# A change to a kernel

A Trainium2 kernel in raw Bass. Each change is traced through the code before it is run; then its result is given, and at the end why.

## The inputs

From the reference program:

~~~python
kernel_name = 'mk_macaron_d1_jaxref_r4_be4fd2'
~~~

The reference program's inputs, by name, type and shape:

~~~text
L0_attn_x: float32 [2, 4096, 256]
L0_attn_Wq: float32 [256, 256]
L0_attn_Wk: float32 [256, 256]
L0_attn_Wv: float32 [256, 256]
L0_attn_Wb: float32 [256, 4]
L0_attn_conv_q_w: float32 [256, 1, 4]
L0_attn_conv_k_w: float32 [256, 1, 4]
L0_attn_conv_v_w: float32 [256, 1, 4]
L0_attn_rms_w: float32 [64]
L0_attn_Wo: float32 [256, 256]
L0_ffn_gate_w: float32 [256, 8]
L0_ffn_w1: float32 [8, 256, 128]
L0_ffn_w2: float32 [8, 128, 256]
L0_ffn_w3: float32 [8, 256, 128]
~~~

## The kernel

This version passes the check below. Parts that the changes do not touch are left out, as marked.

~~~python
from contextlib import ExitStack
import concourse.bass as bass
from concourse import mybir
P = 128
B, L, DM = 2, 4096, 256
NT = B * L // P
KC = DM // P
E, HF = 8, 128
TPB = 4
TB = TPB * P
H, D, KW = 4, 64, 4
PR = H // 2
NB = NT // TPB
GB = 8
NG = NT // GB
PAIRS = E * (E - 1) // 2
TS = 2
# ... lines 18 to 20 left out
ROW = DM + 5
# ... lines 22 to 31 left out
def wait(eng, sem, value):
    if not (isinstance(value, int) and value <= 0):
        eng.wait_ge(sem, value)
def pass_by(eng, passed):
    eng.sem_inc(passed, 1)
def blocks_of(eng, body, count):
    body(0, 0, 0)
    body(0, 1, 1)
    with eng.Fori(1, count // 2 - 1) as i:
# ... lines 41 to 44 left out
class Kept:
    def __init__(self, ctx, nc):
        def sb(n, shape, dt=F32):
            return ctx.enter_context(nc.sbuf_tensor(n, shape, dt))
# ... lines 49 to 54 left out
        self.ident = sb("ident", [P, P])
# ... lines 56 to 60 left out
        self.ws = sb("ws", [P, E, 2, 3, DM], F32R)
        self.stage = self.raw_w[:, 0:E * 3 * DM].rearrange("p (e q d) -> p e q d", e=E, q=3)
        self.table = Table(sb)
    def semaphore(self, n):
# ... lines 65 to 70 left out
class Table:
# ... lines 72 to 110 left out
    def work_out(self, dve, ends, ident, step, recorded):
        count, count_i, tiles, change, record = self.count, self.count_i, self.tiles, self.change, self.record
        n = PAIRS + 1
        dve.tensor_tensor(count[:], ends[:, 1:n], self.first_row[:], ALU.subtract).then_inc(step, 1)
# ... lines 115 to 118 left out
        dve.tensor_tensor(change[:, 3], ends[:, 1:n + 1], ends[:, 0:n], ALU.subtract).then_inc(step, 1)
# ... lines 120 to 143 left out
        dve.tensor_tensor(self.again[:], self.start[:], record[:, 2:3], ALU.subtract).then_inc(step, 1)
        dve.wait_ge(step, 16)
        dve.tensor_scalar(self.spread[:], ident[:], self.again[:, 0:1], 1.0, ALU.mult, ALU.mult).then_inc(recorded, 1)
    def turn(self, pe, place, room, ident, ones, recorded, turned):
        pe.wait_ge(recorded, 1)
        for r in range(3):
            last = pe.transpose(place[0:1, r * P:(r + 1) * P], self.record[:, r:r + 1], ident[:])
# ... lines 151 to 165 left out
def load_experts(sp, stage, fresh, loaded):
    for q in range(KC):
        for h, w in enumerate((fresh.w1, fresh.w3)):
            sp.dma_start(stage[:, :, q, h * HF:(h + 1) * HF],
                         w.rearrange("e (c p) h -> c p e h", p=P)[q]).then_inc(loaded, 16)
    sp.dma_start(stage[:, :, 2, :], fresh.w2.rearrange("e h d -> h e d")).then_inc(loaded, 16)
# ... lines 172 to 176 left out
def ffn(nc, name, src, rows, sums, kept, fresh, first_stage):
    ctx = ExitStack()
    with ctx:
        def sb(n, shape, dt=F32):
            return ctx.enter_context(nc.sbuf_tensor(f"{name}_{n}", shape, dt))
        def sem(n):
            return kept.semaphore(f"{name}_{n}")
        def sems(n, k):
            return [sem(f"{n}{j}") for j in range(k)]
        ident = kept.ident
        ws, raw_w, stage, tab, table = kept.ws, kept.raw_w, kept.stage, kept.tab, kept.table
        rank, codes = kept.rank, kept.codes
        gws = sb("gws", [P, KC, E])
        before = sb("before", [P, P])
# ... lines 191 to 193 left out
        xb = sb("xb", [P, 4, GB, ROW])
# ... lines 195 to 225 left out
        flat = xb[:].rearrange("p k j d -> p (k j d)")
# ... lines 227 to 232 left out
        to = sb("to", [P, NW, TS], I32)
        sil = sb("sil", [P, TS, 2, HF])
# ... lines 235 to 237 left out
        if first_stage:
# ... lines 239 to 241 left out
            attention_sets = [(kept.wqkv[:, 0, :, j], kept.wqkv[:, 1, :, j], astage[:, j]) for j in range(3)] + \
                [(kept.wbs[:, 0], kept.wbs[:, 1], bstage[:])]
        def pt(n, shape):
            return ctx.enter_context(nc.psum_tensor(f"{name}_{n}", shape, F32))
        both = pt("both", [P, 2, KC, TB])
        quiet = pt("quiet", [P, 512])
        pos = pt("pos", [P, 512])
        yb = pt("yb", [P, TPB, DM])
        tr = [yb[:, 2 - 2 * k:4 - 2 * k].rearrange("p q (j t) -> p q j t", j=TS) for k in range(2)]
        hp = [both[:, k].rearrange("p c t -> p (c t)").rearrange("p (j e d) -> p j e d", j=TS, e=2) for k in range(2)]
        ht, y = quiet, pos
        lg = yb[:].rearrange("p j (s d) -> p (j s) d", s=2)
        COPIES = P // E
        x_loaded = sems("x_loaded", 4)
        x_first, goal_made, first_loaded, xs_first = sem("x_first"), sem("goal_made"), sems("first_loaded", TS), sem("xs_first")
        consts, cleared, coded, id_set = sem("consts"), sem("cleared"), sem("coded"), sem("id_set")
        g_loaded, w_loaded, w_hi, w_lo = (sem(n) for n in ("g_loaded", "w_loaded", "w_hi", "w_lo"))
        stats_part, stats_ready, std_ready, rstd_part, rstd_ready, colsum_done, colsum_ready, norm_part = (sem(n) for n in (
            "stats_part", "stats_ready", "std_ready", "rstd_part", "rstd_ready", "colsum_done", "colsum_ready", "norm_part"))
        xT_done, xT_ready, lg_done, lg_read = (sem(n) for n in ("xT_done", "xT_ready", "lg_done", "lg_read"))
        pick, mask_ready, exp_ready, pos_done = (sem(n) for n in ("pick", "mask_ready", "exp_ready", "pos_done"))
        scl_part, scl_ready, row_part, row_made = (sem(n) for n in ("scl_part", "scl_ready", "row_part", "row_made"))
        scattered = sems("scattered", 4)
        tab_step, tab_recorded, tab_turned, tab_ready, filled = (sem(n) for n in (
            "tab_step", "tab_recorded", "tab_turned", "tab_ready", "filled"))
        row_loaded, stored, xs_ready = sems("row_loaded", NW), sems("stored", NW), sem("xs_ready")
        xs_vector = sem("xs_vector")
        (to_ready, tr_done, xhi_ready, xlo_ready, up_done, sil_ready, hid_ready, hT_done, hhi_ready, hlo_ready,
         down_done, y_ready) = (sem(n) for n in (
             "to_ready", "tr_done", "xhi_ready", "xlo_ready", "up_done", "sil_ready", "hid_ready", "hT_done",
             "hhi_ready", "hlo_ready", "down_done", "y_ready"))
        if first_stage:
            attn_loaded, attn_scaled, attn_hi, attn_lo = (sem(n) for n in (
                "attn_loaded", "attn_scaled", "attn_hi", "attn_lo"))
        NORM, PICK, ROWS, MADE = 4, 14, 5, 3
        CONSTS = 8 + Table.MADE
        TERMS = [(0, 0), (0, 1), (1, 0)]
        ATTN = 20
        x_v = src.rearrange("(n j p) d -> n p j d", j=GB, p=P)
        block = ctx.enter_context(nc.Block(no_gpsimd_drain=True))
        def wait_x(eng, m, h):
            if m == 0 and h == 0:
                eng.wait_ge(x_first, 16)
            elif m > 0 or h == 1:
                eng.wait_ge(x_loaded[m % 4], 16 * (m // 4 + 1))
        def wait_rows(eng, k):
            if k == 0:
                for j in range(TS):
                    eng.wait_ge(first_loaded[j], 16)
            else:
                eng.wait_ge(row_loaded[k % NW], 16 * TS * (k // NW + (k % NW > 0)))
        def wait_scattered(eng):
            for b in range(4):
                eng.wait_ge(scattered[b], 16 * GB * (NG // 4))
        def registers(a, b, engine, most):
            _, got = nc.values_load_multi_w_load_instructions(
                tab[0:1, a:b], engines=[engine], min_val=0, max_val=most,
                skip_runtime_bounds_check_because="the table holds experts' numbers, and rows of the lists")
            return got
        @block.sync
        def _(sp):
            def load_x(m):
                wait(sp, scattered[m % 4], 16 * GB * (m // 4))
                sp.dma_start(xb[:, m % 4, :, 0:DM], x_v[m]).then_inc(x_loaded[m % 4], 16)
            def load_rows(k):
                if k >= NW:
                    sp.wait_ge(stored[k % NW], 16 * TS * (k // NW))
                places = registers(2 * P + TS * k, 2 * P + TS * (k + 1), mybir.EngineType.SP, NROWS - P)
                for j, r in enumerate(places):
                    sp.dma_start(xw[k % NW][:, j], rows[bass.ds(r, P)])\
                      .then_inc(row_loaded[k % NW] if k > 0 else first_loaded[j], 16)
            def load_attention_weights():
                for j, w in enumerate((fresh.wk, fresh.wv, fresh.wq, fresh.wo)):
                    sp.dma_start(astage[:, j], w.rearrange("(c p) n -> p c n", p=P)).then_inc(attn_loaded, 16)
                sp.dma_start(bstage[:], fresh.wb.rearrange("(c p) n -> p c n", p=P)).then_inc(attn_loaded, 16)
                for j, w in enumerate((fresh.ck, fresh.cv, fresh.cq)):
                    sp.dma_start(kept.taps[:, j], w.rearrange("(r p) o k -> p r (o k)", p=P)).then_inc(attn_loaded, 16)
# ... lines 319 to 321 left out
            if first_stage:
                sp.dma_start(xb[:, 0, 0:TPB, 0:DM], x_v[0, :, 0:TPB]).then_inc(x_first, 16)
                sp.dma_start(xb[:, 0, TPB:, 0:DM], x_v[0, :, TPB:]).then_inc(x_loaded[0], 16)
                for m in range(1, 4):
                    load_x(m)
            if first_stage:
                load_experts(sp, stage, fresh, w_loaded)
                sp.wait_ge(consts, CONSTS)
                for m in range(4, NG):
# ... lines 331 to 335 left out
            for k in range(NST):
                load_rows(k)
                if first_stage and k == ATTN - 8:
                    sp.wait_ge(w_lo, E)
# ... lines 340 to 343 left out
        def _(pe):
            def turn_tokens(m, h):
                wait_x(pe, m, h)
                wait(pe, xT_ready, 2 * (m - 1) + h + 1)
                for j in range(TPB):
                    for q in range(KC):
                        last = pe.transpose(both[:, h, q, j * P:(j + 1) * P],
                                            xb[:, m % 4, TPB * h + j, q * P:(q + 1) * P], ident[:])
# ... lines 352 to 381 left out
            def stay_awake(count):
                for _ in range(count):
                    pe.matmul(quiet[:, 0:P], ident[:], ident[:], start=True, stop=True, skip_group_check=True)
            def turn_rows(k):
                if k == 1:
                    pe.wait_ge(xs_vector, 1)
                elif k > 1:
                    pe.wait_ge(xs_ready, k - 1)
                wait(pe, xhi_ready, k - 1)
                wait(pe, xlo_ready, k - 1)
                for j in range(TS):
                    if k == 0:
                        pe.wait_ge(xs_first, j + 1)
                    for q in range(KC):
                        last = pe.transpose(tr[k % 2][:, q, j], xs[:, k % 2, j, q * P:(q + 1) * P], ident[:])
                last.then_inc(tr_done, 1)
            def up(k, experts):
# ... lines 399 to 405 stand in the diff
                        for t, (a, b) in enumerate(TERMS):
                            for q in range(KC):
                                last = pe.matmul(hp[k % 2][:, j, e], (xhi, xlo)[b][:, k % 2, q, j * P:(j + 1) * P],
                                                 ws[:, bass.ds(experts[2 * j + e], 1), a, q].rearrange("p o d -> p (o d)"),
                                                 start=(e == 0 and t == 0 and q == 0), stop=(t == 2 and q == KC - 1),
                                                 skip_group_check=True)
                last.then_inc(up_done, 1)
            def turn_hidden(k):
                pe.wait_ge(hid_ready, k + 1)
                wait(pe, hhi_ready, k)
                wait(pe, hlo_ready, k)
                for j in range(TS):
                    for e in range(2):
                        n = 2 * j + e
                        last = pe.transpose(ht[:, n * P:(n + 1) * P], hid[:, k % 2, j, e], ident[:])
                last.then_inc(hT_done, 1)
            def down(k, experts):
# ... lines 423 to 425 left out
                for j in range(TS):
                    for e in range(2):
                        n = 2 * j + e
                        for t, (a, b) in enumerate(TERMS):
                            last = pe.matmul(y[:, j * DM:(j + 1) * DM], (hhi, hlo)[b][:, k % 2, n * P:(n + 1) * P],
                                             ws[:, bass.ds(experts[n], 1), a, 2].rearrange("p o d -> p (o d)"),
                                             start=(n == 0 and t == 0), stop=(e == 1 and t == 2), skip_group_check=True)
                last.then_inc(down_done, 1)
            if first_stage:
                pe.wait_ge(id_set, 2)
                for h in range(2):
                    turn_tokens(0, h)
                pe.wait_ge(g_loaded, 16)
                for h in range(2):
                    logits(0, h)
                column_sums()
                for m in range(NG):
                    if m + 1 < NG:
                        for h in range(2):
                            turn_tokens(m + 1, h)
                        stay_awake(8)
                    positions(m)
                    if m + 1 < NG:
                        for h in range(2):
                            logits(m + 1, h)
                pe.wait_ge(lg_read, NG)
                table.turn(pe, pos, yb[:, 2, 0:P], ident, ones, tab_recorded, tab_turned)
                stay_awake(28)
# ... lines 454 to 461 stand in the diff
            for k in range(NST):
                experts.append(registers(2 * TS * k, 2 * TS * (k + 1), mybir.EngineType.PE, E - 1))
                up(k, experts[k])
                if k + 2 < NST:
                    turn_rows(k + 2)
                if k >= 1:
                    turn_hidden(k - 1)
                if k >= 2:
                    down(k - 2, experts[k - 2])
            turn_hidden(NST - 1)
            for k in range(NST - 2, NST):
                down(k, experts[k])
        @block.vector
        def _(dve):
            def ln_stats(m):
                wait(dve, stats_ready, m)
                wait(dve, row_made, MADE * (m - 3))
                for j in range(GB):
                    if j % TPB == 0:
                        wait_x(dve, m, j // TPB)
                    dve.bn_stats(stats[:, j, :], xb[:, m % 4, j, 0:DM]).then_inc(stats_part, 1)
# ... lines 483 to 491 left out
            def rstd(m):
                return xb[:, m % 4, :, DM + 1]
            def shift(m):
                return xb[:, m % 4, :, DM + 2]
# ... lines 496 to 523 left out
            def choose(m):
# ... lines 525 to 529 left out
                dve.tensor_tensor(lsub[:, :, 0:E], normed_lg[:], over(lmax[:]), ALU.subtract).then_inc(pick, 1)
# ... lines 531 to 568 left out
            def row_ends(m):
# ... lines 570 to 575 left out
                dve.tensor_tensor(ordered[:], order[:], scl[:, 0:1].broadcast_to([P, 2, GB]), ALU.mult).then_inc(row_made, 1)
                dve.wait_ge(row_made, n + 2)
                dve.tensor_tensor(xb[:, m % 4, :, DM + 3:], ordered[:].rearrange("p e j -> p j e"),
                                  over(scl[:, 1], 2), ALU.max).then_inc(row_made, 1)
            def places(m):
                n = ROWS * m
                dve.wait_ge(pos_done, m + 1)
                dve.tensor_tensor(row[:], pos[:, 0:GB * PAIRS].rearrange("p (j e) -> p j e", e=PAIRS),
                                  nextrow[:, m % 2, 1:PAIRS + 1].unsqueeze(1).broadcast_to([P, GB, PAIRS]), ALU.add)\
                   .then_inc(row_part, 1)
                dve.tensor_tensor(nextrow[:, (m + 1) % 2, 1:PAIRS + 1], nextrow[:, m % 2, 1:PAIRS + 1],
                                  pos[:, GB * PAIRS:(GB + 1) * PAIRS], ALU.add).then_inc(row_part, 1)
                dve.wait_ge(row_part, n + 2)
                dve.tensor_tensor(chosen[:], choice, row[:], ALU.mult).then_inc(row_part, 1)
                dve.wait_ge(row_part, n + 3)
                dve.tensor_reduce(slot[:], chosen[:], AX.X, ALU.add).then_inc(row_part, 1)
                dve.wait_ge(row_part, n + 4)
# ... lines 593 to 600 stand in the diff
                wait(dve, stored[k % NW], 16 * TS * (k // NW))
                if k == 0 and first_stage:
                    dve.wait_ge(tab_ready, 3)
                dve.scalar_tensor_tensor(to[:, k % NW], table.late[:, TS * k:TS * (k + 1)], float(B * L),
                                         xw[k % NW][:, :, DM], ALU.mult, ALU.add).then_inc(to_ready, 1)
            def vector_scaled(k):
                wait_rows(dve, k)
                if first_stage:
                    wait_scattered(dve)
                for j in range(TS):
                    row = xw[k % NW][:, j]
                    last = dve.tensor_scalar(xs[:, k % 2, j], row[:, 0:DM], row[:, DM + 1:DM + 2], row[:, DM + 2:DM + 3],
                                             ALU.mult, ALU.add)
                last.then_inc(xs_vector, 1)
            def low_part(k):
                dve.wait_ge(xhi_ready, k + 1)
                wait(dve, up_done, k - 1)
                dve.tensor_tensor(xlo[:, k % 2], tr[k % 2].rearrange("p q j t -> p q (j t)"), xhi[:, k % 2].bitcast(F32),
                                  ALU.subtract).then_inc(xlo_ready, 1)
            def hidden(k):
                wait(dve, hT_done, k - 1)
                for j in range(TS):
                    dve.wait_ge(sil_ready, TS * k + j + 1)
                    for e in range(2):
                        last = dve.scalar_tensor_tensor(hid[:, k % 2, j, e], hp[k % 2][:, j, e, HF:],
                                                        xw[k % NW][:, j, DM + 3 + e:DM + 4 + e], sil[:, j, e],
                                                        ALU.mult, ALU.mult)
                last.then_inc(hid_ready, 1)
            def low_hidden(k):
                dve.wait_ge(hhi_ready, k + 1)
                wait(dve, down_done, k - 1)
                dve.tensor_tensor(hlo[:, k % 2], ht[:], hhi[:, k % 2].bitcast(F32), ALU.subtract).then_inc(hlo_ready, 1)
# ... lines 633 to 637 left out
            def split_attention_weights(k):
                if k == ATTN:
                    dve.wait_ge(attn_loaded, 16 * 10)
                    dve.tensor_scalar(kept.wos[:], astage[:, 3], rms2[:, 0:1], float(D) ** 0.5, ALU.mult, ALU.mult)\
                       .then_inc(attn_scaled, 1)
                else:
                    dve.wait_ge(attn_hi, k - ATTN)
                    hi, lo, raw = attention_sets[k - ATTN - 1]
                    dve.tensor_tensor(lo, raw, hi.bitcast(F32), ALU.subtract).then_inc(attn_lo, 1)
            if first_stage:
# ... lines 648 to 656 left out
                for m in range(2):
                    ln_stats(m)
                dve.wait_ge(cleared, 10)
                dve.wait_ge(coded, 2 * E - 1)
                dve.wait_ge(consts, CONSTS)
                column_sums_out()
                rstds(0)
                for m in range(NG):
                    norm_products(m)
                    choose(m)
                    scores(m)
                    row_ends(m)
                    if m + 1 < NG:
                        rstds(m + 1)
                    places(m)
                    if m + 2 < NG:
                        ln_stats(m + 2)
# ... lines 674 to 681 stand in the diff
            goals(1)
            low_part(1)
            for k in range(NST):
                hidden(k)
                if k + 2 < NST:
                    low_part(k + 2)
                if k >= 2:
                    results(k - 2)
                if k >= 1:
                    low_hidden(k - 1)
                if k + 2 < NST:
                    goals(k + 2)
                if first_stage and ATTN <= k < ATTN + 5:
                    split_attention_weights(k)
            low_hidden(NST - 1)
            for k in range(NST - 2, NST):
                results(k)
        @block.scalar
        def _(act):
# ... lines 701 to 707 left out
            def goals_in(m):
                if m == 0:
                    act.wait_ge(consts, CONSTS)
                act.activation(xb[:, m % 4, :, DM], goal[:, GB * m:GB * (m + 1)], ACT.Copy).then_inc(goal_made, 1)
# ... lines 712 to 715 left out
            def split_high(e):
                if e == 0:
                    act.wait_ge(w_loaded, 16 * 5)
                act.activation(ws[:, e, 0], stage[:, e], ACT.Copy).then_inc(w_hi, 1)
            def scaled(k):
                if k > 0:
                    wait_rows(act, k)
                if k == 0 and first_stage:
# ... lines 724 to 739 left out
            def silu(k):
                act.wait_ge(up_done, k + 1)
                wait(act, hid_ready, k)
                for j in range(TS):
                    for e in range(2):
                        last = act.activation(sil[:, j, e], hp[k % 2][:, j, e, 0:HF], ACT.Silu,
# ... lines 746 to 756 left out
            if first_stage:
                act.dma_start(gws[:], fresh.gate_w.rearrange("(c p) e -> p c e", p=P)).then_inc(g_loaded, 16)
                for h in range(2):
                    turned(0, h)
                goals_in(0)
                stds(0)
                for m in range(NG):
                    if m + 1 < NG:
                        turned(m + 1, 0)
                        if m == 0:
                            stds(1)
                    exps(m)
                    if m + 1 < NG:
                        turned(m + 1, 1)
                        goals_in(m + 1)
                    if m > 0:
                        split_high(m - 1)
# ... lines 774 to 779 stand in the diff
            scaled(2)
            for k in range(NST):
                silu(k)
                if k + 2 < NST:
                    high_part(k + 2)
                if k >= 1:
                    high_hidden(k - 1)
                if k + 3 < NST:
                    scaled(k + 3)
                if first_stage and ATTN < k < ATTN + 5:
                    round_attention_weights(k)
            high_hidden(NST - 1)
        @block.gpsimd
        def _(pool):
            def scatter(m):
                pool.wait_ge(row_part, ROWS * (m + 1))
                pool.wait_ge(row_made, MADE * (m + 1))
                pool.wait_ge(goal_made, m + 1)
                for j in range(GB):
                    pool.indirect_dma_start(
                        out=rows, out_offset=bass.IndirectOffsetOnAxis(ap=slots[:, m % 2, j:j + 1], axis=0),
                        in_=xb[:, m % 4, j, :], in_offset=None).then_inc(scattered[m % 4], 16)
            def put(k):
                pool.wait_ge(to_ready, k + 1)
                pool.wait_ge(y_ready, k + 1)
                for j in range(TS):
                    if k + 3 < NST:
                        if j == 0:
                            pool.wait_ge(up_done, k + 4)
                        else:
                            pool.wait_ge(down_done, k + 2)
                    pool.indirect_dma_start(
                        out=sums, out_offset=bass.IndirectOffsetOnAxis(ap=to[:, k % NW, j:j + 1], axis=0),
                        in_=xw[k % NW][:, j, 0:DM], in_offset=None,
                        bounds_check=B * L - 1, oob_is_err=False).then_inc(stored[k % NW], 16)
            if first_stage:
                pool.memset(ident[:], 0.0).then_inc(id_set, 1)
                pool.wait_ge(id_set, 1)
                pool.affine_select(out=ident[:], in_=ident[:], compare_op=ALU.not_equal, fill=1.0, base=0,
                                   pattern=[[-1, P]], channel_multiplier=1).then_inc(id_set, 1)
                pool.memset(eps[:], EPS).then_inc(consts, 1)
                pool.memset(before[:], 1.0).then_inc(consts, 1)
# ... lines 822 to 832 left out
            if first_stage:
                for m in range(NG):
# ... lines 835 to 837 left out
def attention(nc, name, src, dst, rows, n_dram, i_dram, kept, fresh):
    ctx = ExitStack()
    NS = L // P
# ... lines 841 to 844 left out
    with ctx:
        def sb(n, shape, dt=F32):
            return ctx.enter_context(nc.sbuf_tensor(f"{name}_{n}", shape, dt))
        def sem(n):
            return kept.semaphore(f"{name}_{n}")
        def sems(n, k):
            return [sem(f"{n}{j}") for j in range(k)]
        wqkv, wbs, wos, taps, ident = kept.wqkv, kept.wbs, kept.wos, kept.taps, kept.ident
# ... lines 853 to 869 left out
        raw_w = kept.raw_w
# ... lines 871 to 874 left out
        wsf = kept.ws[:].rearrange("p e k q d -> p (e k q d)").bitcast(F32)
# ... lines 876 to 906 left out
        on = sb("on", [P, 2, DM])
# ... lines 908 to 911 left out
        before = sb("before", [P, P])
        ones = sb("ones", [P, P])
        rank, codes = kept.rank, kept.codes
# ... lines 915 to 947 left out
        def pt(n, shape):
            return ctx.enter_context(nc.psum_tensor(f"{name}_{n}", shape, F32))
        fr = pt("fr", [P, 3, 512])
# ... lines 951 to 953 left out
        mask_step, masks, zeroed = (sem(n) for n in ("mask_step", "masks", "zeroed"))
        x_loaded = sems("x_loaded", 2)
        (stats_part, stats_ready, rstd_part, factors_ready, nmr_ready, xn_ready, xT_done, xhi_ready, xlo_ready, qkv_done,
         beta_done, hist_ready, raw_ready, tap0_ready, conv_step, bth_ready, bT_done, beta_ready, silu_ready,
         turned, sq_ready, ss_ready, ktok_ready, kn_ready, rk_ready, cc_ready, vtok_ready, vn_ready) = (sem(n) for n in (
# ... lines 959 to 962 left out
        gram_done = sem("gram_done")
        nn_ready, gram_read = sem("nn_ready"), sem("gram_read")
        tu_whole = sems("tu_whole", 2)
        diagonal = sem("diagonal")
        tx_done, tx_ready, u64_done = (sem(n) for n in ("tx_done", "tx_ready", "u64_done"))
        blocks_out, blocks_in, lower_ready, solve_step, inv_out, i16_ready, rest_ready = (sem(n) for n in (
            "blocks_out", "blocks_in", "lower_ready", "solve_step", "inv_out", "i16_ready", "rest_ready"))
        (t16_done, odd16_ready, x16_done, x16_ready, u16_done, r32_first, r32_ready, t32_done, x32_done, i32_ready, x32_ready,
         u32_done, tu_part, tu_ready) = (sem(n) for n in (
             "t16_done", "odd16_ready", "x16_done", "x16_ready", "u16_done", "r32_first", "r32_ready", "t32_done", "x32_done",
             "i32_ready", "x32_ready", "u32_done", "tu_part", "tu_ready"))
        ks_done, r_ready, mid_done, mid_ready, ds_done, s_ready = (
            sems(n, 2) for n in ("ks_done", "r_ready", "mid_done", "mid_ready", "ds_done", "s_ready"))
        osum_ready = sem("osum_ready")
        (o_done, osq_ready, oms_ready, on_ready, oT_done, oT_ready, y_done,
         y_read, res_loaded, stored) = (sem(n) for n in (
             "o_done", "osq_ready", "oms_ready", "on_ready", "oT_done", "oT_ready",
             "y_done", "y_read", "res_loaded", "stored"))
# ... lines 981 to 987 stand in the diff
                             "grstd_ready", "gnorm_part", "gpick", "gmask_ready", "gexp_ready", "gscl_part",
                             "gscl_ready", "gpos_done", "grow_part", "grow_made"))
        xg_loaded, gscattered = sems("xg_loaded", GB // 2), sems("gscattered", 3)
        block = ctx.enter_context(nc.Block(no_gpsimd_drain=True))
        x_v = src.rearrange("(s n p) d -> n p s d", s=2, p=P)
        x2_v = dst.rearrange("(s n c p) d -> n c p s d", s=2, c=4, p=P)
        o_v = dst.rearrange("(s n p) d -> n p s d", s=2, p=P)
        TERMS = [(0, 0), (0, 1), (1, 0)]
        SOLVE = 2 * SB - 4
        ZEROED = 8
        OUT = 5
        NORM, PICK, ROWS, MADE = 4, 14, 5, 5
        LAST = NS // 4 - 1
        SIZES = (3, 2, 3)
        def part_of(j):
            return 0 if j < 3 else 1 if j < 5 else 2
        def counts_of(n):
            a, b = GB * PAIRS, (GB + 1) * PAIRS
            place = fr[:, 0] if n >= LAST - 1 else sc[:, 1, DM:]
# ... lines 1007 to 1010 left out
        def steps_of(eng, body):
# ... lines 1012 to 1020 left out
            for i in range(2, NS // 4 - 1):
                for c in range(4):
                    go(i, c, True, True, True, True, True, True)
            for c in range(4):
                go(NS // 4 - 1, c, c < 1, c < 2, c < 3, True, True, True)
            go(NS // 4, 0, False, False, False, False, True, True)
            for c in range(1, 4):
                go(NS // 4, c, False, False, False, False, False, True)
        @block.sync
        def _(sp):
            def hold(sem, value):
                wait(sp, sem, value)
# ... lines 1033 to 1051 left out
            def load_step(n, c):
                hold(stored, 16 * (4 * n + c + 1))
                for k in sorted({part_of(2 * c), part_of(2 * c + 1)}):
                    hold(gscattered[k], 16 * SIZES[k] * n)
                sp.dma_start(xg[:, 2 * c:2 * c + 2, 0:DM], x2_v[n, c]).then_inc(xg_loaded[c], 16)
            def load_weights():
                hold(sq_ready, NS)
                for h in range(2):
                    hold(mid_done[h], NS)
                load_experts(sp, kept.stage, fresh, w_loaded)
# ... lines 1062 to 1085 left out
            def body(f, g, t, s, u, v):
# ... lines 1087 to 1089 left out
                if s:
                    load_residual(s)
                    if s[0] == NS - 1:
# ... lines 1093 to 1103 left out
            hold(stored, 16 * NS)
            sp.wait_ge(tab_ready, 2)
            for k in range(3):
                hold(gscattered[k], 16 * SIZES[k] * (NS // 4))
        @block.tensor
        def _(pe):
            def keep_busy(out, count):
                for _ in range(count):
                    pe.matmul(out, ident[:], ident[:], start=True, stop=True, skip_group_check=True)
            def fill(f):
                m = f[0]
                pe.wait_ge(raw_ready, 3 * m + 2)
                keep_busy(fr[:, 2, 0:P], 4)
            def x_turn(f):
                m = f[0]
                wait(pe, vtok_ready, m)
                keep_busy(fr[:, 0, 0:P], 3)
                pe.wait_ge(xn_ready, m + 1)
                for q in range(KC):
                    for s in range(2):
                        last = pe.transpose(fr[:, 0, (2 * q + s) * P:(2 * q + s + 1) * P],
                                            xn[:, s, q * P:(q + 1) * P], ident[:])
# ... lines 1126 to 1132 left out
            def qkv(f, j):
# ... lines 1134 to 1141 left out
                for r in range(PR):
                    last = project(fr[:, (2, 0, 1)[j], r * 2 * P:(r + 1) * 2 * P],
                                   wqkv[:, :, :, j, :], slice(r * P, (r + 1) * P), r == 0)
                last.then_inc(qkv_done, 1)
            def beta_rows(f):
                m = f[0]
                project(fr[0:H, 1, 0:2 * P], wbs, slice(0, H), True).then_inc(beta_done, 1)
            def beta_turn(f):
# ... lines 1150 to 1152 left out
                for s in range(2):
                    last = pe.transpose(fr[:, 0, s * H:(s + 1) * H], bth[:, s * P:(s + 1) * P], ident[0:H, 0:H])
                last.then_inc(bT_done, 1)
            def turn_back(f):
# ... lines 1157 to 1159 left out
                for s in range(2):
                    for j in range(2):
                        for r in range(PR):
                            last = pe.transpose(fr[:, 1 + s, (2 * j + r) * P:(2 * j + r + 1) * P],
                                                kq[:, par, r, s, 1 - j, :], ident[:])
                last.then_inc(turned, 1)
                pe.wait_ge(beta_ready, m + 1)
                for s in range(2):
                    for r in range(PR):
                        last = pe.transpose(fr[:, 0, (2 * s + r) * P:(2 * s + r + 1) * P], vch[:, r, s, :], ident[:])
# ... lines 1170 to 1194 left out
            def turn16(t):
                m = t[0]
                pe.wait_ge(gram_read, min(PR * (m + 2), PR * NS) if isinstance(m, int) else PR * (m + 2))
                pe.wait_ge(i16_ready, 16 * (m + 1))
                pe.transpose(tp[:, 0, 0:P], i16[:].rearrange("p b c -> p (b c)"), ident[:]).then_inc(t16_done, 1)
# ... lines 1200 to 1224 left out
            def first_products32(t):
                m, par, _ = t
                pe.wait_ge(r32_ready, m + 1)
                for s in range(2):
                    last = pe.transpose(tp[:, 1, 192 + s * P:192 + (s + 1) * P],
                                        r32[:, s].rearrange("p s f c -> p (s f c)"), ident[:])
# ... lines 1231 to 1254 left out
            def first_products64(t):
# ... lines 1256 to 1259 left out
                for h in range(H):
                    for s in range(2):
                        pe.matmul(tp[64 * s:64 * s + 64, 0, h * 64:(h + 1) * 64], tu[0:64, h // 2, s, h % 2, 0:64],
                                  ident[0:64, 0:64], start=(h == 0), stop=True, skip_group_check=True)
# ... lines 1264 to 1284 left out
            def gate_turn(u):
                m, par, _ = u
                pe.wait_ge(y_read, m + 1)
                for s in range(2):
                    pe.wait_ge(s_ready[s], m + 3 if not isinstance(m, int) else min(m + 3, NS + 1))
                for q in range(KC):
                    for s in range(2):
                        last = pe.transpose(sc[:, 0, (2 * q + s) * P:(2 * q + s + 1) * P],
                                            xres[:, par % 2, s, q * P:(q + 1) * P], ident[:])
# ... lines 1294 to 1307 left out
            def positions(v, u):
                n = v[0]
                pe.wait_ge(gmask_ready, n + 1)
                if n >= LAST - 1:
                    pe.wait_ge(vtok_ready, NS)
# ... lines 1313 to 1375 left out
            def out_turn(st):
                m = st[0]
                pe.wait_ge(on_ready, m + 1)
                for r in range(PR):
                    for s in range(2):
                        last = pe.transpose(ob[:, (2 * r + s) * P:(2 * r + s + 1) * P],
                                            on[:, s, r * P:(r + 1) * P], ident[:])
# ... lines 1383 to 1393 left out
            def body(f, g, t, s, u, v):
# ... lines 1395 to 1437 left out
                if s:
                    out_turn(s)
                if t and isinstance(t[0], int) and (t[0] == 0):
                    column_sums()
                if u:
                    gate_turn(u)
                if t:
                    first_products64(t)
                if s:
                    out_project(s)
                if t:
                    second_products64(t)
                if u:
                    gate_products(u, v)
                if f:
                    turn_back(f)
                if v and v[1] == 3 and (v[0] != LAST - 1):
# ... lines 1455 to 1460 stand in the diff
                m, par, turn = f
                dve.wait_ge(x_loaded[par % 2], 16 * (turn + 1))
                wait(dve, xn_ready, m)
                for s in range(2):
                    dve.bn_stats(stats[:, s, :], xin[:, par % 2, s, :]).then_inc(stats_part, 1)
                dve.wait_ge(stats_part, 2 * (m + 1))
                for s in range(2):
                    last = dve.bn_aggr(mv[:, s, :], stats[:, s, :])
                last.then_inc(stats_ready, 1)
                wait(dve, factors_ready, m)
                dve.wait_ge(stats_ready, m + 1)
                dve.tensor_scalar(var_eps, mv[:, :, 1], EPS, None, ALU.add).then_inc(rstd_part, 1)
            def norm_shift(f):
                m, par, turn = f
                dve.wait_ge(factors_ready, m + 1)
                wait(dve, xn_ready, m)
                dve.scalar_tensor_tensor(nmr[:], mv[:, :, 0], -1.0, rstd, ALU.mult, ALU.mult).then_inc(nmr_ready, 1)
            def x_low(f):
                m = f[0]
                dve.wait_ge(xhi_ready, m + 1)
                dve.tensor_tensor(xlo[:].rearrange("p c t -> p (c t)"), fr[:, 0, :],
                                  xhi[:].rearrange("p c t -> p (c t)").bitcast(F32), ALU.subtract).then_inc(xlo_ready, 1)
# ... lines 1483 to 1494 left out
            def betas(f):
# ... lines 1496 to 1498 left out
                dve.tensor_scalar(beta[:].rearrange("p s h -> p (s h)"), fr[:, 0, 0:2 * H], 0.5, 0.5, ALU.mult,
# ... lines 1500 to 1554 left out
            def remainder(st):
                m, par, _ = st
                for s in range(2):
                    dve.wait_ge(ks_done[s], m + 1)
                    dve.wait_ge(vn_ready, m + 1)
                    dve.tensor_tensor(vn[:, par, s, :], vn[:, par, s, :], sc[:, s, 0:DM], ALU.subtract)\
# ... lines 1561 to 1630 left out
            def gate_first(v):
# ... lines 1632 to 1637 left out
                dve.tensor_tensor(lsub[:, :, 0:E], gnormed[:], over(lmax[:]), ALU.subtract).then_inc(gpick, 1)
# ... lines 1639 to 1690 left out
            def gate_row_ends(v):
                n = v[0]
                k = MADE * n
                for i in range(3):
                    wait(dve, gscattered[i], 16 * SIZES[i] * n)
# ... lines 1696 to 1705 left out
            def gate_ends(v):
                n = v[0]
                each, total = counts_of(n)
                ends = kept.ends[:, 1:PAIRS + 1]
# ... lines 1710 to 1715 left out
            def gate_places(v):
# ... lines 1717 to 1722 left out
                for k in range(3):
                    wait(dve, gscattered[k], 16 * SIZES[k] * n)
# ... lines 1725 to 1744 left out
            def body(f, g, t, s, u, v):
                more = f and (not (isinstance(f[0], int) and f[0] + 1 >= NS))
# ... lines 1747 to 1800 left out
                if v and v[1] == (3 if v[0] == LAST else 0) and (v[0] != LAST - 1):
                    gate_row_ends(v)
                if more:
                    norm_shift(after(f))
                if s:
                    residual(s)
                if t and isinstance(t[0], int) and (t[0] == 0):
                    column_sums_out()
                if f:
                    norms(f)
                if v and v[1] == 3 and (v[0] != LAST - 1):
                    gate_ends(v)
                if v and v[1] == (3 if v[0] == LAST else 0) and (v[0] != LAST - 1):
                    gate_places(v)
                if u:
                    gate_products_out(u, v)
            steps_of(dve, body)
# ... lines 1818 to 1823 stand in the diff
                m, par, _ = f
                wait(act, xn_ready, m - 1)
                act.dma_start(xin[:, par % 2], x_v[m]).then_inc(x_loaded[par % 2], 16)
            def norm_in(f):
                m, par, turn = f
                act.wait_ge(nmr_ready, m + 1)
                act.wait_ge(x_loaded[par % 2], 16 * (turn + 1))
                wait(act, xT_done, m)
                for s in range(2):
                    last = act.activation(xn[:, s, :], xin[:, par % 2, s, :], ACT.Identity, scale=rstd[:, s:s + 1],
                                          bias=nmr[:, s:s + 1])
                last.then_inc(xn_ready, 1)
            def x_high(f):
                m = f[0]
                act.wait_ge(xT_done, m + 1)
                wait(act, qkv_done, 3 * m)
                act.activation(xhi[:].rearrange("p c t -> p (c t)"), fr[:, 0, :], ACT.Copy).then_inc(xhi_ready, 1)
# ... lines 1841 to 1847 left out
            def raw_out(f, j):
# ... lines 1849 to 1851 left out
                act.activation(raw[:, j].rearrange("p r s t -> p (r s) t")[:, :, KW - 1:],
                               fr[:, (2, 0, 1)[j], :].rearrange("p (g t) -> p g t", t=P), ACT.Copy).then_inc(raw_ready, 1)
# ... lines 1854 to 1861 left out
            def beta_tanh(f):
# ... lines 1863 to 1865 left out
                act.activation(bth[:], fr[0:H, 1, 0:2 * P], ACT.Tanh, scale=0.5).then_inc(bth_ready, 1)
            def silus(f, j):
# ... lines 1868 to 1873 left out
                act.activation(out, acc[:, j], ACT.Silu).then_inc(silu_ready, 1)
            def squares(f):
# ... lines 1876 to 1878 left out
                act.activation(sq.rearrange("p s j d -> p s (j d)"), fr[:, 1:3, :], ACT.Square).then_inc(sq_ready, 1)
                wait(act, ds_done[1], m - 3)
                act.activation(ktok[:, par], fr[:, 1:3, 0:DM], ACT.Copy).then_inc(ktok_ready, 1)
                act.wait_ge(turned, 2 * (m + 1))
                wait(act, vn_ready, m)
                act.activation(vtok[:], fr[:, 0, :], ACT.Copy).then_inc(vtok_ready, 1)
# ... lines 1885 to 1962 left out
            def body(f, g, t, s, u, v):
                more = f and (not (isinstance(f[0], int) and f[0] + 1 >= NS))
# ... lines 1965 to 2010 left out
            act.wait_ge(w_loaded, 16 * 5)
            act.wait_ge(o_done, NS)
            for s in range(2):
                act.wait_ge(ds_done[s], NS)
            for e in range(E):
                act.activation(kept.ws[:, e, 0], kept.stage[:, e], ACT.Copy).then_inc(w_hi, 1)
        @block.gpsimd
        def _(pool):
# ... lines 2019 to 2038 left out
            def gate_scatter(v, first_tile, end):
# ... lines 2040 to 2044 left out
                for j in range(first_tile, end):
                    pool.indirect_dma_start(
                        out=rows, out_offset=bass.IndirectOffsetOnAxis(ap=slots[:, j:j + 1], axis=0),
                        in_=xg[:, j, :], in_offset=None).then_inc(gscattered[part_of(j)], 16)
# ... lines 2049 to 2078 left out
            pool.iota(kept.ends[:, 1:PAIRS + 1], [[REGION, PAIRS]], base=P, channel_multiplier=0,
                      allow_small_or_imprecise_dtypes=True).then_inc(g_set, 1)
            pool.memset(kept.ends[:, 0:1], 0.0).then_inc(g_set, 1)
            pool.memset(kept.ends[:, PAIRS + 1:], float(P)).then_inc(g_set, 1)
# ... lines 2083 to 2090 left out
            def invert_blocks(g, first, end):
# ... lines 2092 to 2096 left out
                for j in range(first, end):
# ... lines 2098 to 2103 left out
                    pool.tensor_tensor(v[:, j + 1:, 0:j], v[:, j + 1:, 0:j], term[:, 0:k, 0:j], ALU.subtract)\
# ... lines 2105 to 2136 left out
            def body(f, g, t, s, u, v):
                more = f and (not (isinstance(f[0], int) and f[0] + 1 >= NS))
# ... lines 2139 to 2174 left out
                if v and v[1] == 3 and isinstance(v[0], int) and (v[0] == NS // 4 - 1):
                    gate_scatter(v, 0, GB)
            steps_of(pool, body)
def build(nc, x, wq, wk, wv, wb, cq, ck, cv, rms_w, wo, gate_w, w1, w2, w3, out):
# ... lines 2179 to 2185 left out
    with ExitStack() as ctx:
        kept = Kept(ctx, nc)
        ffn(nc, "ffn1", flat_x, rows, x1, kept, fresh, True)
        kept.clear_semaphores()
        attention(nc, "attn", x1, x2, rows, n_dram, i_dram, kept, fresh)
        kept.clear_semaphores()
        ffn(nc, "ffn2", x2, rows, flat_out, kept, fresh, False)
# ... lines 2193 to 2212 left out
~~~

## The check

Each version is built for the chip and then run in the instruction-level simulator with its race detector on. The run must end, and the outputs must be finite and agree with the reference within bounds. A version can fail by a data race, a semaphore race, a deadlock, NaN or inf, wrong values, a read of memory that it has not written, or a refusal by the build. The simulator fills memory that was never written with NaN and refuses most reads of bytes that still belong to an earlier tile. The race detector takes semaphore waits and drains, with what follows from them, as order. Queue order serves between TensorE's matmuls and transposes, except in the row-tile case below; on another engine it does not order a compute instruction's write after an earlier compute instruction's read, whatever the distance. It also counts as data races, when nothing orders them, two engines on one PSUM bank and 32-partition quadrant, reads included; two matmuls from different row tiles of one tiling mode into one bank and quadrant; and two Pool instructions in which different Q7 cores both read or both write the same 16 partitions, the cores being counted from each operand's start partition. A wait on an engine's compute instruction covers its earlier compute instructions. Most reads of SBUF or PSUM bytes last written under another tensor's name are refused, padding included.

## Change 1, to the kernel above

~~~diff
--- before.py
+++ after.py
@@ -399,7 +399,7 @@
                 wait(pe, hid_ready, k - 1)
                 pe.wait_ge(xhi_ready, k + 1)
                 pe.wait_ge(xlo_ready, k + 1)
-                if k == 0:
+                if k == 0 and first_stage:
                     pe.wait_ge(w_lo, E)
                 for j in range(TS):
                     for e in range(2):
@@ -454,8 +454,12 @@
                 pe.wait_ge(tab_ready, 3)
                 pe.wait_ge(w_hi, E)
                 pe.wait_ge(xT_ready, 2 * NG)
+                pe.wait_ge(scattered[(NG - 1) % 4], 16 * (GB * (NG // 4) - 3))
+                stay_awake(22)
+                wait_scattered(pe)
+                stay_awake(10)
             else:
-                stay_awake(12)
+                stay_awake(24)
             turn_rows(0)
             turn_rows(1)
             experts = []
@@ -593,8 +597,7 @@
                 wait(dve, scattered[(m - 2) % 4], 16 * GB * ((m - 2) // 4 + 1))
                 dve.tensor_copy(slots[:, m % 2], slot[:]).then_inc(row_part, 1)
             def split_low(e):
-                if first_stage:
-                    dve.wait_ge(w_hi, e + 1)
+                dve.wait_ge(w_hi, e + 1)
                 dve.tensor_tensor(ws[:, e, 1], stage[:, e], ws[:, e, 0].bitcast(F32), ALU.subtract).then_inc(w_lo, 1)
             def goals(k):
                 wait_rows(dve, k)
@@ -674,8 +677,9 @@
                 dve.wait_ge(row_part, ROWS * NG)
                 table.work_out(dve, nextrow[:, NG % 2], ident, tab_step, tab_recorded)
                 table.take(dve, pos, yb[:, 2, 0:P], tab, tab_turned, tab_ready)
-            for e in range(E):
-                split_low(e)
+            if first_stage:
+                for e in range(E):
+                    split_low(e)
             vector_scaled(1)
             low_part(0)
             goals(0)
@@ -774,6 +778,7 @@
                     if m + 2 < NG:
                         stds(m + 2)
                 split_high(NG - 1)
+            act.activation(sil[:, 0, 0, 0:1], ident[:, 0:1], ACT.Silu)
             scaled(0)
             high_part(0)
             high_part(1)
@@ -981,7 +986,7 @@
         g_set, g_loaded, colsum_done, colsum_ready = (sem(n) for n in ("g_set", "g_loaded", "colsum_done", "colsum_ready"))
         tab_step, tab_recorded, tab_turned, tab_ready = (sem(n) for n in (
             "tab_step", "tab_recorded", "tab_turned", "tab_ready"))
-        w_loaded, w_hi = sem("w_loaded"), sem("w_hi")
+        w_loaded, w_hi, w_lo = sem("w_loaded"), sem("w_hi"), sem("w_lo")
         (gT_done, gT_ready, glg_done, glg_read, gstats_part, gmv_ready, gvar_ready, grstd_ready, gnorm_part, gpick,
          gmask_ready, gexp_ready, gscl_part, gscl_ready, gpos_done, grow_part, grow_made) = (
             sem(n) for n in ("gT_done", "gT_ready", "glg_done", "glg_read", "gstats_part", "gmv_ready", "gvar_ready",
@@ -1455,6 +1460,8 @@
                     positions(v, u)
             steps_of(pe, body)
             kept.table.turn(pe, fr[:, 0], fr[:, 1, 0:P], ident, ones, tab_recorded, tab_turned)
+            pe.wait_ge(gscattered[2], 16 * (SIZES[2] * (NS // 4) - 2))
+            keep_busy(fr[:, 2, 0:P], 22)
         @block.vector
         def _(dve):
             def norm_stats(f):
@@ -1818,6 +1825,10 @@
             dve.wait_ge(grow_part, ROWS * (NS // 4))
             kept.table.work_out(dve, kept.ends, kept.ident, tab_step, tab_recorded)
             kept.table.take(dve, fr[:, 0], fr[:, 1, 0:P], kept.tab, tab_turned, tab_ready)
+            for e in range(E):
+                dve.wait_ge(w_hi, e + 1)
+                dve.tensor_tensor(kept.ws[:, e, 1], kept.stage[:, e], kept.ws[:, e, 0].bitcast(F32), ALU.subtract)\
+                   .then_inc(w_lo, 1)
         @block.scalar
         def _(act):
             def load_x(f):
~~~

### Trace

1. The diff, in order.
- `up`: the `w_lo` wait now holds only in the first stage.
- PE before `turn_rows(0)`, first stage: a wait on `scattered[(NG - 1) % 4]`, 22 matmuls into `quiet`, `wait_scattered(pe)`, 10 more. In the other stage 12 matmuls become 24.
- `split_low`: the `w_hi` wait becomes unconditional, and its loop runs only in the first stage.
- ACT: a one-column Silu from `ident` into `sil`.
- Attention: a semaphore `w_lo`; on PE a wait on `gscattered[2]` and 22 matmuls into `fr[:, 2, 0:P]`; on DVE eight subtractions into `kept.ws[:, e, 1]`.

2. Who makes the low halves for ffn2? In attention ACT writes `kept.ws[:, e, 0]` with `.then_inc(w_hi, 1)` after `act.wait_ge(w_loaded, 16 * 5)`. `load_experts` issues 2*2+1 = 5 DMAs, so 80 is the full count. DVE waits `w_hi` at 1, 4, 8 for e = 0, 3, 7, and so inherits the landed stage as well as the high half. It writes under the name `ws`, the same tensor ffn2 reads. The ffn2 `up` then has no wait of its own and rests on the block end and `kept.clear_semaphores()`. The old code already read attention's high halves in ffn2 across that boundary without a wait; the boundary's body is left out.

3. Is `kept.ws[:, e, 1]` free when DVE writes it? Attention also views it as `wsf`. Before the first `w_hi`, ACT waits `o_done` at NS = 32 and both `ds_done` at 32, so DVE follows those PE instructions transitively. The DVE's own earlier work is behind `tab_recorded` and `tab_turned`: `table.turn` waits `recorded`, whose last increment comes at the end of `work_out`. The pieces of `wsf` lie in lines 876 to 906 and its Pool users in other lines left out, so nothing is charged there. The operands are three SBUF tensors of equal shape, starting at partition 0, which is legal for DVE.

4. The ACT addition: `act.activation(sil[:, 0, 0, 0:1], ident[:, 0:1], ACT.Silu)`. Is `ident` written? In the first stage `goals_in(0)` waits `consts` at `CONSTS`, and Pool's memsets on `consts` follow the `affine_select` on `ident`; that wait covers the earlier instructions. In ffn2 `ident` is kept. Does the later `silu(0)` write the same column in order? It waits `up_done` at 1; PE's `up(0)` waited `xhi_ready` at 1, incremented by ACT after this instruction. The chain is complete, and both operands are [128, 1].

5. PE matmuls into `quiet`: `stay_awake(28)` writes the same bank just before. The next user is `turn_hidden(0)`, on PE; its reader on ACT waits `hT_done`, and its reader on DVE waits `hhi_ready`, which follows. No other reader enters between, so no bank conflict arises from the 22, 10 or 24.

6. Attention's matmuls go to `fr[:, 2, 0:P]`, bank 2 of `fr`. Could ACT still read that bank? `squares` and the `ktok` copy read `fr[:, 1:3, ...]`; the `vtok` copy follows them on ACT, and PE's `positions` for `n >= LAST - 1` has `pe.wait_ge(vtok_ready, NS)`. DVE's earlier reads precede `tab_recorded`, which `table.turn` awaits. DVE's `take` meanwhile reads `fr[:, 0]` and `fr[:, 1, 0:P]`, banks 0 and 1. Different banks, so this closes.

7. Can the new PE waits hang? Ffn1: NT = 64, NG = 8, so the semaphore is `scattered[3]`, fed by m = 3 and m = 7 with 8 DMAs each of 16: final value 256. The wait is 16*(8*2 - 3) = 208, reachable. Pool's `scatter(7)` needs `row_part` at 40, `row_made` and `goal_made`, all produced before PE's late waits. Attention: `SIZES[2]` = 3, NS//4 = 8, total 24 DMAs, wait 16*22 = 352 of 384. The last scatter follows DVE's `gate_places`, before `work_out`. No cycle appears.

8. Which increments meet 208? At the end of m = 3 the value is 128, and m = 7 comes only afterwards, since `load_x(7)` waits `scattered[3]` at 128. Then Pool issues eight indirect DMAs in a row, each `.then_inc(scattered[m % 4], 16)`, with no wait between j = 0 and j = 7. The wait for 208 wants 5 of those 8. Which five? The Trainium skill's DMA page says that the engines of a DMA finish independently, that two DMAs in flight sharing a semaphore can fill each other's count, and that only the full total shows landing. DMA j = 6 may supply part of the count in place of j = 4, so different increments can meet this wait.

9. Does a full wait following it cure that? `wait_scattered(pe)` at 256 makes the data order sound, and nothing is read between the two waits except `ident` into `quiet`. So values and memory races are unharmed. The check, however, judges the wait itself: a wait that different increments can meet is a semaphore race, whether or not data hangs on it.

10. Are there such waits in the printed passing code, by contrast? `wait_rows` waits `row_loaded` at whole groups of TS, and uses separate `first_loaded[j]` for k = 0 where j is awaited singly. `x_first` is split from `x_loaded[0]` for half a tile. `gscattered` is three semaphores with `SIZES` 3, 2, 3, and `load_step` awaits `16 * SIZES[k] * n`, always whole groups. `stored` is awaited at `16 * TS * (k // NW)`. Partial counts over DMAs issued together are avoided on every one of these, so 208 is new in kind.

11. The attention wait repeats it: j = 5, 6, 7 of the last group take `gscattered[2]` from 336 to 384, and 352 is met by the first of the three to land, whichever that is. Pool issues them in one loop in `gate_scatter` with no wait between. No order of completion on that queue is stated by any line.

12. Weighing. The ws hand-over, the Silu, the PSUM banks and the counts close where printed lines decide them. The partial-count waits in steps 8 and 11 do not: they are ambiguous, and the ffn1 one comes first. The forecast is a semaphore race on `scattered[3]` at 208. The doubt is whether the detector takes one Pool queue's DMAs as incrementing in issue order, in which case the version would pass.

Verdict before the run: it fails with a semaphore race (chance of passing: 30 in 100).

### Result

The version failed with a semaphore race.

~~~text
SemaphoreRace: PE (I-1286) waits for semaphore $140 ffn1_scattered3 >= 208, which can be met by Pool (I-13672) (incremented it to 144), Pool (I-13675) (incremented it to 160), Pool (I-13678) (incremented it to 176), Pool (I-13681) (incremented it to 192), Pool (I-13684) (incremented it to 208) and also by Pool (I-13681) (incremented it to 192), Pool (I-13684) (incremented it to 208), Pool (I-13687) (incremented it to 224), Pool (I-13690) (incremented it to 240), Pool (I-13693) (incremented it to 256): on hardware the wait may pass after either.
~~~

## Trying a fix

Step 8 found it: `ffn1_scattered3 >= 208` wants five of the eight increments 144 to 256, and the message names two such sets. Step 11 found the same slip at 352. Whole counts of `scattered[(NG - 2) % 4]` and `gscattered[1]` keep the early wake-up before the last scatters land.

~~~diff
--- before.py
+++ after.py
@@ -455,5 +455,5 @@
                 pe.wait_ge(w_hi, E)
                 pe.wait_ge(xT_ready, 2 * NG)
-                pe.wait_ge(scattered[(NG - 1) % 4], 16 * (GB * (NG // 4) - 3))
+                pe.wait_ge(scattered[(NG - 2) % 4], 16 * GB * (NG // 4))
                 stay_awake(22)
                 wait_scattered(pe)
@@ -1461,5 +1461,5 @@
             steps_of(pe, body)
             kept.table.turn(pe, fr[:, 0], fr[:, 1, 0:P], ident, ones, tab_recorded, tab_turned)
-            pe.wait_ge(gscattered[2], 16 * (SIZES[2] * (NS // 4) - 2))
+            pe.wait_ge(gscattered[1], 16 * SIZES[1] * (NS // 4))
             keep_busy(fr[:, 2, 0:P], 22)
         @block.vector
~~~

Both waits now ask for a final count of 256, `GB * (NG // 4)` and `SIZES[1] * (NS // 4)` being 16 DMAs each, so every increment is needed and none is left over. Neither can hang, since Pool's scatters do not depend on these late PE waits. `wait_scattered(pe)` stays. The remaining risk is a second fault behind the first, most likely in attention's new writes to `kept.ws[:, e, 1]`, whose aliases are partly left out. Chance of passing: 86 in 100.

The patched version passed the check.

The pass confirms that both waits, now for all 256 of one semaphore, leave the check nothing ambiguous; no chip ran it, and the `gscattered[2]` slip was never reported. The patch cures the fault. It gives up the pacing by tile 7: the 22 matmuls follow tile 6's scatters, in attention those of j = 3 and 4. No other printed partial wait needs mending.

## Why change 1 failed

For a wait on at least a count that DMAs in flight are to fill, an increment left out of that count is safe only when it is ordered after the wait or after the increments that were counted. The last three scatters of m = 7 are ordered after neither. The Trainium skill's DMA page gives the reason: DMAs in flight on one semaphore finish independently. Before the change the printed waits on `scattered` were for whole tiles.

A chip would get no wrong data from the bad wait: only `stay_awake(22)` follows it, and `wait_scattered(pe)` then demands all 256 before PE reaches `turn_rows(0)`. The early pass would change timing alone.

The trace in hindsight. Steps 8 and 9 decided it and hold. The result settles the doubt in step 12: the detector does not take the DMAs of Pool's queue as landing in issue order.

Step 11's second fault, on `gscattered[2]`, was not reported, and no run shows it alone. The patched version does not have it: it waits on `gscattered[1]` at 16 * 2 * 8 = 256, that semaphore's full total.

Steps 2 and 3 leave the block boundary and the users of `wsf` open, because those lines are left out. The patched version keeps the hand-over of the low halves and passed with it.

To carry over. When a change waits for part of the DMAs issued together on one semaphore, count whether other members of the group could supply the same total. Where they could, order them after the wait or after the increments it counts, or wait for a whole group instead, on an earlier group's semaphore or on one given to the part, even where the wait only paces warm-up work.
